# A change to a kernel

A Trainium2 kernel in raw Bass. Each change is traced through the code before it is run; then its result is given, and at the end why.

## The inputs

From the reference program:

~~~python
kernel_name = 'mk_pixart_seq_d2_seqx_r4_b3f794'
~~~

The reference program's inputs, by name, type and shape:

~~~text
x: float32 [2, 1024, 256]
cond_1024: float32 [2, 256]
ctx_1024: float32 [2, 154, 256]
L0_xcond_ln_gamma: float32 [256]
L0_xcond_ln_beta: float32 [256]
L0_xcond_Wq: float32 [256, 256]
L0_xcond_Wk: float32 [256, 256]
L0_xcond_Wv: float32 [256, 256]
L0_xcond_router_W: float32 [768, 3]
L0_xcond_router_b: float32 [3]
L0_xcond_e_w1: float32 [3, 768, 512]
L0_xcond_e_b1: float32 [3, 512]
L0_xcond_e_w2: float32 [3, 512, 256]
L0_xcond_e_b2: float32 [3, 256]
L0_xcond_gate_w1: float32 [768, 256]
L0_xcond_gate_b1: float32 [256]
L0_xcond_gate_w2: float32 [256, 256]
L0_xcond_gate_b2: float32 [256]
L0_xcond_out_w: float32 [256, 256]
L0_xcond_out_b: float32 [256]
L1_xcond_Wq: float32 [256, 256]
L1_xcond_bq: float32 [256]
L1_xcond_Wkv: float32 [256, 512]
L1_xcond_bkv: float32 [512]
L1_xcond_Wp: float32 [256, 256]
L1_xcond_bp: float32 [256]
L1_xcond_Wss_q: float32 [256, 512]
L1_xcond_bss_q: float32 [512]
L1_xcond_Wss_kv: float32 [256, 512]
L1_xcond_bss_kv: float32 [512]
~~~

## The kernel

This version passes the check below. Parts that the changes do not touch are left out, as marked.

~~~python
from contextlib import ExitStack
import concourse.bass as bass
from concourse import mybir
F32 = mybir.dt.float32
F32R = mybir.dt.float32r
ALU = mybir.AluOpType
ACT = mybir.ActivationFunctionType
AX = mybir.AxisListType
P = 128
BATCH, SEQ, D, CTX = 2, 1024, 256, 154
KC = D // P
TILE = 256
NSUB = TILE // P
TPB = SEQ // TILE
NT = BATCH * TPB
TAIL = CTX - P
EXPERTS, RH = 3, 512
ZCOLS = D + EXPERTS * RH
UCOLS = 256
NU = ZCOLS // UCOLS
HEADS, DH = 16, D // 16
PAIRS = HEADS // 2
GROUPS = HEADS // 4
STACK = 96
KROWS = STACK + 4
BROWS = STACK + 4
# ... lines 27 to 30 left out
ERING = 6
# ... lines 32 to 40 left out
C_ID, C_HEAD, C_ROW, C_PAIR, C_GROUP, C_SIGN, C_LOW, C_SEL = 0, 128, 130, 134, 136, 141, 142, 143
C_VEC = 151
BCOLS = 16
MROWS = STACK
# ... lines 45 to 47 left out
NCONST = C_RB + 4
def slot_heads():
    return [2 * (g + GROUPS * (i // 2)) + i % 2 for g in range(GROUPS) for i in range(4)]
def shape_constants(np):
# ... lines 52 to 58 left out
    c[STACK:KROWS, C_PAIR] = (1, 0, 1, 0)
    c[STACK:KROWS, C_PAIR + 1] = (0, 1, 0, 1)
# ... lines 61 to 63 left out
    c[STACK:BROWS, C_SIGN] = (-1, 1, 1, 1)
    for i in range(PAIRS):
        c[(i, 32 + i), C_SEL + i] = 1
    c[64:STACK, C_LOW] = 1
    c[STACK + 1, C_LOW] = 1
    return c
def packed(np, v):
# ... lines 71 to 82 left out
    contexts = np.zeros((BATCH, P, KC, 160), np.float32)
    tokens = np.zeros((P, BATCH, 2, D), np.float32)
    for b in range(BATCH):
# ... lines 86 to 108 left out
STEPS = {
# ... lines 110 to 137 left out
    "scalar": {
# ... lines 139 to 153 left out
        "route": ["pm", "pd"],
        "logit": ["ex"],
        "z": ["t"],
        "h": ["h"],
        "gate": ["g"],
        "xhat": ["xh"],
        "qx": ["x0", "x1"],
        "query": ["q0", "q1"],
        "row": ["h"],
        "score": ["e"],
        "raw": ["v"],
# ... lines 165 to 171 stand in the diff
        "vt": ["l"],
        "w2": ["l"],
        "cb": ["cb"],
        "silu": ["sc"],
        "group": ["b"],
        "mod": ["mod"],
        "bq": ["bq"],
        "keyn": ["var"],
        "key": ["k", "kh", "kl", "v", "vt"],
        "ln": ["var"],
        "att": ["t"],
# ... lines 183 to 201 left out
    "gpsimd": {
        "setup2": ["fill", "ones"],
# ... lines 204 to 214 left out
        "zero": ["h", "l0", "l1"],
# ... lines 216 to 283 left out
SETUP = {
# ... lines 285 to 290 left out
    "fill": (120.23, 120.27, 120.77, 120.82, 121.09, 121.76, 121.98, 127.05, 127.63, 128.86, 129.54, 129.71, 131.45, 131.47),
    "sel": 114.7, "unstack": 105, "bias2": (26.4, 26.7), "zero": 102.7,
# ... lines 293 to 295 left out
def schedule():
# ... lines 297 to 302 left out
    for name in ("setup", "load", "warm"):
# ... lines 304 to 321 left out
    for name in ("zero", "sel", "unstack"):
# ... lines 323 to 325 left out
    for i in range(FILLS):
        place(SETUP["fill"][i], ("fill", i))
    for t in range(NT):
# ... lines 329 to 349 left out
        for c in range(PAIRS):
# ... lines 351 to 375 left out
INSTANCE = {
# ... lines 377 to 381 left out
    "evac": lambda t, j: EXPERTS * t + j - 1, "most": lambda t, u: NSUB * PAIRS * t + u,
# ... lines 383 to 388 left out
def build(nc, a, out):
    with ExitStack() as ctx:
        def sem(name):
            return ctx.enter_context(nc.semaphore(name))
        def psum(name, shape):
            return ctx.enter_context(nc.psum_tensor(name, shape, F32))
        Z = psum("hidden_banks", [P, 2, 512])
# ... lines 396 to 402 left out
        def put(name, shape, dt=F32, offset=None):
            size = 4
            for n in shape[1:]:
                size *= n
            o = at[0] if offset is None else offset
            if offset is None:
                at[0] += (size + 31) // 32 * 32
            return nc.alloc_sbuf_tensor_at(name, shape, dt, offset=o)
# ... lines 411 to 418 left out
            return made + [start]
        CN = put("constants", [P, NCONST])
        ident = CN[:, C_ID:C_ID + P]
        GAM, BET, BQ0, BK = (CN[:, C_VEC + i:C_VEC + i + KC] for i in (V_GAMMA, V_BETA, V_BQ, V_BK))
        CO = CN[:, C_VEC + V_COND:C_VEC + V_COND + BATCH * KC].rearrange("p (b k) -> p k b", k=KC)
        B2T = CN[:, C_VEC + V_B2:C_VEC + V_B2 + EXPERTS * KC].rearrange("p (e k) -> p k e", k=KC)
        BSS = CN[:, C_VEC + V_BSS:C_VEC + V_BSS + 8]
        RW = CN[:, C_RW:C_RW + 18].rearrange("p (k e) -> p k e", e=EXPERTS)
        RB = CN[:, C_RB:C_RB + EXPERTS]
        weights_at = at[0]
        WNh = put("hidden_w_high", [P, KC, ZCOLS], F32R)
# ... lines 430 to 436 stand in the diff
        GWh = put("gate_out_high", [P, KC, D], F32R)
        GWl = put("gate_out_low", [P, KC, D], F32R)
        WQh = put("query_w_high", [P, KC, D], F32R)
        WQl = put("query_w_low", [P, KC, D], F32R)
        WPh = put("proj_w_high", [P, GROUPS, D], F32R)
        WPl = put("proj_w_low", [P, GROUPS, D], F32R)
        A = put("score_w", [P, BATCH, KC, CTX + EXPERTS])
# ... lines 444 to 450 stand in the diff
        BSEL = put("bias_rows", [P, 2 + EXPERTS], F32R)
        columns_at = at[0]
        B2G = put("second_bias_columns", [P, KC, P])
        COT = put("condition_silu", [P, KC, BATCH])
        MOD = put("modulation", [P, 8, BATCH])
        BQ = put("query_bias", [P, KC, BATCH])
        HALF = put("minus_half", [P, NSUB])
        ST0 = put("stats0", [P, NSUB, 6])
        MV0 = put("mean_var0", [P, NSUB, 2])
        RS0 = put("rstd0", [P, NSUB])
        ST1 = put("stats1", [P, NSUB, 6])
# ... lines 462 to 464 left out
        TC = put("condition_tanh", [P, KC, BATCH])
# ... lines 466 to 480 left out
        LT = [put(f"tail_rows{b}", [P, KC, 32]) for b in range(BATCH)]
# ... lines 482 to 485 left out
        keys1_at = keys_at + 4 * PAIRS * 2 * CTX
# ... lines 487 to 490 left out
        assert used1 <= keys1_at + 4 * PAIRS * 2 * CTX
# ... lines 492 to 503 left out
        PTh = put("probs_T_high", [P, 2, TILE], F32R)
        PTl = put("probs_T_low", [P, 2, TILE], F32R)
        PTD = put("probs_T_tail", [P, 2, TILE], F32R)
        EB = put("exps", [P, NSUB, CTX], offset=at[0])
        xhat_at = at[0]
        XH0 = put("x_hat0", [P, NSUB, D])
        NXf = put("normed", [P, KC, TILE])
        PB = put("probs", [P, NSUB, P + STACK])
        GWR, CBF, CBH, _ = run(hidden_at, [("gate_out_raw", [P, KC, D], F32), ("second_bias_full", [P, D], F32),
                                           ("second_bias_high", [P, D], F32R)])
        BR, BRH, BRL, _ = run(high_at, [("hidden_bias", [ZCOLS // BCOLS, BCOLS], F32), ("hidden_bias_high", [ZCOLS // BCOLS, BCOLS], F32R),
                                        ("hidden_bias_low", [ZCOLS // BCOLS, BCOLS], F32R)])
# ... lines 516 to 522 stand in the diff
            ("sums_spread", [P, GROUPS, TILE], F32), ("outs_high", [P, GROUPS, TILE], F32R),
            ("outs_low", [P, GROUPS, TILE], F32R)])
        SDL, AHL, ALL, _ = run(weights_at, [
            ("last_sums_spread", [P, GROUPS, TILE], F32), ("last_outs_high", [P, GROUPS, TILE], F32R),
            ("last_outs_low", [P, GROUPS, TILE], F32R)])
        DUP = put("outs_twice", [P, GROUPS, TILE], offset=outs_at - 4 * GROUPS * TILE)
        DUPL = put("last_outs_twice", [P, GROUPS, TILE], offset=weights_at + 2 * 4 * GROUPS * TILE)
        SDN, AHN, ALN, spare = run(weights_at + 4 * KC * ZCOLS, [
            ("next_sums_spread", [P, GROUPS, TILE], F32), ("next_outs_high", [P, GROUPS, TILE], F32R),
            ("next_outs_low", [P, GROUPS, TILE], F32R)])
        DUPN = put("next_outs_twice", [P, GROUPS, TILE], offset=spare - 4 * GROUPS * TILE)
        SUMF = put("last_sums_first", [P, TILE], offset=spare)
        assert spare + 4 * TILE <= weights_at + 2 * 4 * KC * ZCOLS
        QSL, RAWL, spare = run(experts_at, [
            ("last_query_stack", [STACK, PAIRS, TILE], F32R), ("last_outs_and_sums", [P, GROUPS, TILE], F32)])
# ... lines 538 to 541 left out
        NMS, SELT, SELB, after = run(weights_at + 2 * 4 * KC * ZCOLS + 4 * ZCOLS, [
            ("max_halves", [MROWS, 2, TILE], F32R), ("head_rows_of_tails", [MROWS, PAIRS // 2, P], F32R), ("head_rows", [MROWS, PAIRS], F32R)])
        assert after <= weights_at + 2 * 4 * KC * ZCOLS + 2 * 4 * ZCOLS
# ... lines 545 to 547 left out
        XH2, KX, K1, after = run(R1, [("x_hat2", [P, 2, D], F32), ("ctx_mod_T", [P, KC, 224], F32),
                                      ("keys1", [P, KC, KCOLS], F32)])
        keep = R1 + 3 * 4 * KC * TILE
        assert after <= keep
        KMH, KML, VTM, after = run(keep, [("keys1_high", [P, KC, 2, CTX], F32R), ("keys1_low", [P, KC, 2, CTX], F32R),
                                          ("tail_values", [P, D], F32)])
        assert after <= exps_at
        WPR = put("proj_w_raw", [P, GROUPS, D], offset=exps_at)
        at[0] = max(end1, end2)
        setup_at = at[0]
        CXL = put("context_tokens", [P, BATCH, 2, D])
        QL = put("queries_low", [P, KC, TILE], F32R, offset=at[0])
        WQR = put("query_w_raw", [P, KC, D])
        XH1, NMH, NML, _ = run(setup_at, [("x_hat1", [P, NSUB, D], F32), ("max_high", [HEADS, TILE], F32R),
# ... lines 562 to 568 stand in the diff
        def step_sem(engine, stage):
            made = sem(f"{engine}_{stage}")
            steps_of[id(made)] = STEPS[engine][stage]
            return made
        (tensor_cv, tensor_ck, tensor_fold, tensor_vw, tensor_vt, tensor_w2, tensor_cb, tensor_mod, tensor_bq,
         tensor_keyx, tensor_key, tensor_bias2, tensor_norm, tensor_att, tensor_prob, tensor_logit, tensor_z,
         tensor_p, tensor_qx, tensor_query, tensor_most, tensor_row, tensor_score, tensor_value, tensor_proj,
         tensor_last) = (
            step_sem("tensor", s) for s in STEPS["tensor"])
        (scalar_cv, scalar_ck, scalar_fold, scalar_gsplit, scalar_unit, scalar_vw, scalar_vt, scalar_w2,
         scalar_silu, scalar_split, scalar_keyx, scalar_bias2, scalar_norm, scalar_low, scalar_att,
         scalar_route, scalar_logit, scalar_z, scalar_h, scalar_gate, scalar_xhat, scalar_qx, scalar_query,
         scalar_row, scalar_score, scalar_raw, scalar_out) = (
            step_sem("scalar", s) for s in STEPS["scalar"])
        (vector_setup, vector_bias1, vector_fold, vector_vw, vector_vt, vector_w2, vector_cb, vector_silu,
# ... lines 584 to 591 left out
        vector_results = sem("vector_results")
        gpsimd_part = sem("gpsimd_part")
        small_loaded = sem("small_loaded")
        fold_loaded = [sem(f"fold{u}_loaded") for u in range(1, NU)]
        gate_w_loaded = sem("gate_w_loaded")
        first_loaded = [sem(f"first{i}_loaded") for i in range(3)]
        bias_placed = sem("bias_placed")
        x_loaded = [sem(f"x_slot{i}_loaded") for i in range(SLOTS)]
        unit_loaded = [sem(f"unit_ring{i}_loaded") for i in range(URING)]
        hidden_bias_loaded = sem("hidden_bias_loaded")
        out_w_loaded = sem("out_w_loaded")
        broadcasts_loaded = sem("broadcasts_loaded")
        modulation_w_loaded = sem("modulation_w_loaded")
        kv_w_loaded = sem("kv_w_loaded")
        context_tokens_loaded = sem("context_tokens_loaded")
        value_b_loaded = sem("value_b_loaded")
        query_w_loaded = sem("query_w_loaded")
        proj_low_made = sem("proj_low_made")
        proj_w_loaded = sem("proj_w_loaded")
        again_loaded = [sem(f"again_ring{i}_loaded") for i in range(2)]
        keys_placed = [sem(f"keys{b}_placed") for b in range(BATCH)]
        pair_placed = [sem(f"query_pairs{r}_placed") for r in range(GROUPS)]
        maxima_placed = sem("maxima_placed")
        last_keys_placed = sem("last_keys_placed")
        stored = sem("stored")
        def instance(key):
            if key[0] in INSTANCE:
                return INSTANCE[key[0]](*key[1:])
            return key[1]
        def upto(semaphore, key, step):
            names = steps_of[id(semaphore)]
            return instance(key) * len(names) + names.index(step) + 1
        ring_of = ring_users()
        class Count:
            n = 0
            def one(self):
                self.n += 1
                return 1
        for e in STEPS:
# ... lines 631 to 644 left out
        def raw(ap):
            return ap.bitcast(F32)
        def row_source(t, h):
            if t < LAST:
                return NMH[:, :], NML[:, :], HEADS
            return NMS[0:PAIRS, h, :], NMS[32:32 + PAIRS, h, :], PAIRS
# ... lines 651 to 660 left out
        def stack_of(t):
            return QSL if t == LAST else QS
# ... lines 663 to 676 left out
        def _(sp):
            def unit_load(u):
                if u >= URING:
                    sp.wait_ge(tensor_vw, upto(tensor_vw, ("vw", 0, u - URING), "m"))
                    sp.wait_ge(tensor_vt, upto(tensor_vt, ("vt", u - URING), "m"))
                    sp.wait_ge(gpsimd_unit, upto(gpsimd_unit, ("unit", u - URING), "l"))
                sp.dma_start(U[:, u % URING, :, :], a["units"][u]).then_inc(unit_loaded[u % URING], 16)
            def fold_load(u):
                sp.dma_start(W2T[:, u - 1, :, :], a["folds"][:, u - 1, :, :]).then_inc(fold_loaded[u - 1], 16)
            def load(key):
                sp.dma_start(FW0[:, :], a["first"][:, 0, :]).then_inc(first_loaded[0], 16)
                sp.dma_start(FW1[:, :], a["first"][:, 1, :]).then_inc(first_loaded[1], 16)
                sp.dma_start(CN[:, :], a["small"]).then_inc(small_loaded, 16)
                sp.dma_start(X[:, 0, :, :], tokens_of(a["x"], 0)).then_inc(x_loaded[0], 16)
# ... lines 691 to 696 stand in the diff
                        row = STACK + 2 + i
                        sp.dma_start(raw(VWD[row:row + 1, b, :]), raw(part[:, :])).then_inc(bias_placed, 16)
                unit_load(2)
                sp.dma_start(OW[:, :, :], a["out_w"]).then_inc(out_w_loaded, 16)
                sp.dma_start(GWR[:, :, :], a["gate_out"]).then_inc(gate_w_loaded, 16)
                sp.dma_start(CBF[0:32, :], a["gate_rows"]).then_inc(broadcasts_loaded, 16)
                sp.dma_start(OB[:, :], a["out_b"].partition_broadcast(P)).then_inc(broadcasts_loaded, 16)
                unit_load(3)
                fold_load(1)
                unit_load(4)
                fold_load(2)
# ... lines 708 to 721 left out
                        sp.wait_ge(tensor_vw, upto(tensor_vw, ("vw", 0, u), "m"))
                        sp.wait_ge(tensor_vt, upto(tensor_vt, ("vt", u), "m"))
                        sp.wait_ge(gpsimd_unit, upto(gpsimd_unit, ("unit", u), "l"))
                    sp.dma_start(WPR[:, :, :], a["proj_w"]).then_inc(proj_w_loaded, 16)
                    return
                sp.wait_ge(tensor_mod, upto(tensor_mod, ("mod", MODS - 1), "mod"))
                for t in range(2, SLOTS):
                    sp.dma_start(X[:, t, :, :], tokens_of(a["x"], t)).then_inc(x_loaded[t], 16)
            def pair_keys(key):
                b = key[1]
                sp.wait_ge(vector_key, upto(vector_key, key, "kl"))
# ... lines 733 to 740 stand in the diff
                                     raw(part[32 * r:32 * r + 32, :, :, :])).then_inc(keys_placed[b], 16)
            def stack(key):
                t, r = key[1:]
                sp.wait_ge(vector_query, upto(vector_query, ("query", t), "q1"))
                if t == LAST:
                    sp.wait_ge(tensor_p, upto(tensor_p, ("p", LAST, NU - 1), "p"))
                elif t:
                    sp.wait_ge(tensor_score, upto(tensor_score, ("score", t - 1, 3 * r + 2), "s"))
                else:
                    sp.wait_ge(keys_placed[1], 16 * (3 * GROUPS + 1))
                    sp.wait_ge(vector_key, upto(vector_key, ("key", 1), "vt"))
                for j, part in enumerate((QH, QL, QH)):
                    sp.dma_start(raw(stack_of(t)[32 * j:32 * j + 32, 2 * r:2 * r + 2, :]),
                                 raw(part[32 * r:32 * r + 32, :, :])).then_inc(pair_placed[r], 16)
            def row(key):
                t, h = key[1:]
                if t == LAST:
                    return
                sp.wait_ge(vector_row, upto(vector_row, key, "l"))
                high, low, rows = row_source(t, h)
                for j in range(2):
                    for i, part in enumerate((high, low)):
                        dst = STACK + 2 * i + j
                        sp.dma_start(raw(QS[dst:dst + 1, :, :]), raw(part[rows // 2 * j:rows // 2 * j + rows // 2, :])).then_inc(
                            maxima_placed, 16)
            def unstack(key):
                sp.wait_ge(gpsimd_zero, upto(gpsimd_zero, key, "l1"))
                for r in range(GROUPS):
                    rows = slice(32 * r, 32 * r + 32)
                    sp.dma_start(raw(LKH[rows, :, r, :]), raw(KS[1][0:32, 2 * r:2 * r + 2, :, :].rearrange("p f j n -> p f (j n)"))).then_inc(
                        last_keys_placed, 16)
                    for f in range(KC):
                        sp.dma_start(raw(LKL[f][rows, r, :]),
                                     raw(KS[1][64:STACK, 2 * r + f, :, :].rearrange("p j n -> p (j n)"))).then_inc(last_keys_placed, 16)
# ... lines 775 to 795 left out
            parts = {"load": load, "late": late, "stack": stack, "row": row, "proj": proj, "last": last, "reload": reload, "again": again, "key": pair_keys, "unstack": unstack}
# ... lines 797 to 800 left out
        def _(act):
            def setup(key):
# ... lines 803 to 806 left out
            def context_v(key):
                b = key[1]
                act.wait_ge(tensor_cv, upto(tensor_cv, key, "v"))
                act.wait_ge(vector_setup, upto(vector_setup, ("setup", 0), "fill"))
# ... lines 811 to 825 left out
                u = key[1]
                act.wait_ge(unit_loaded[u % URING], 16 * (u // URING + 1))
                nc.scalar.copy(WNh[:, :, unit_columns(u)], U[:, u % URING, 0:KC, :]).then_inc(scalar_unit, 1)
            def gate_split(key):
                act.wait_ge(gate_w_loaded, 16)
                nc.scalar.copy(GWh[:, :, :], GWR[:, :, :]).then_inc(scalar_gsplit, 1)
            def context_w(key):
                b, u = key[1:]
                act.wait_ge(tensor_vw, upto(tensor_vw, key, "m"))
                if b:
                    act.wait_ge(tensor_z, upto(tensor_z, ("z", AGAIN, u), "z"))
                nc.scalar.copy(VWh[:, unit_columns(u)], w_bank(b, u)).then_inc(scalar_vw, 1)
# ... lines 838 to 843 stand in the diff
                    nc.scalar.copy(VWD[0:32, b, unit_columns(u)], tail).then_inc(scalar_vt, 1)
                act.wait_ge(scalar_vt, upto(scalar_vt, key, "h1"))
                nc.scalar.copy(VWD[32:64, :, unit_columns(u)], raw(VWD[0:32, :, unit_columns(u)])).then_inc(scalar_vt, 1)
            def w2(key):
                u = key[1]
                act.wait_ge(tensor_w2, upto(tensor_w2, key, "m"))
                nc.scalar.mul(W2h[:, 2 * (u - 1):2 * u, :], halves(V0[:, :]), 0.25).then_inc(scalar_w2, 1)
            def split(key):
                high, full, loaded = ((WQh, WQR, query_w_loaded), (WPh, WPR, proj_w_loaded))[key[1]]
                act.wait_ge(loaded, 16)
                nc.scalar.copy(high[:, :, :], full[:, :, :]).then_inc(scalar_split, 1)
            def expert_bias(key):
                i = key[1]
                act.wait_ge(tensor_bias2, upto(tensor_bias2, key, "m"))
                if i:
                    nc.scalar.copy(BX3[:, :], V0[:, 0:D]).then_inc(scalar_bias2, 1)
                    return
                act.wait_ge(keys_placed[1], 16 * (3 * GROUPS + 1))
                act.wait_ge(vector_key, upto(vector_key, ("key", 1), "vt"))
                nc.scalar.copy(BX[:, :, :], halves(V0[:, :])).then_inc(scalar_bias2, 1)
            def keyx(key):
                b = key[1]
                act.wait_ge(tensor_keyx, upto(tensor_keyx, key, "t"))
                act.wait_ge(vector_mod, upto(vector_mod, ("mod", MODS - 1), "mod"))
                act.wait_ge(tensor_vt, upto(tensor_vt, ("vt", NU - 1), "m"))
                act.wait_ge(gpsimd_unit, upto(gpsimd_unit, ("unit", NU - 1), "l"))
                for m in range(KC):
                    nc.scalar.activation(KX[:, m, 0:CTX], S[:, 0, 160 * m:160 * m + CTX], ACT.Identity,
                                         scale=MOD[:, 4 + m, b:b + 1], bias=MOD[:, 6 + m, b:b + 1])
                    nc.scalar.activation(KX[:, m, CTX:CTX + TAIL], S[:, 0, 160 * m + P:160 * m + CTX], ACT.Identity,
                                         scale=MOD[:, 4 + m, b:b + 1], bias=MOD[:, 6 + m, b:b + 1]).then_inc(scalar_keyx, 1)
            def norm(key):
# ... lines 876 to 894 left out
            def route(key):
# ... lines 896 to 900 left out
                nc.scalar.copy(PTD[0:STACK, t % 2, :], H[0:STACK, TILE:2 * TILE]).then_inc(scalar_route, 1)
# ... lines 902 to 970 left out
            def score(key):
                t, w = key[1:]
                if w >= ERING:
                    act.wait_ge(tensor_value, upto(tensor_value, ("value", t, (w - ERING) // 3), "v"))
# ... lines 975 to 979 left out
                nc.scalar.activation(E[:, w % ERING, :], S[:, ring_of[key][0], :], ACT.Exp).then_inc(scalar_score, 1)
# ... lines 981 to 993 left out
            parts = {"setup": setup, "silu": silu, "cv": context_v, "ck": context_k, "fold": fold, "gsplit": gate_split, "unit": unit, "vw": context_w, "vt": context_tail,
# ... lines 995 to 1001 left out
        def _(dve):
# ... lines 1003 to 1007 left out
                dve.wait_ge(vector_results, results.n)
                for s, rows in chunks:
                    v.bn_aggr(mean_var[0:rows, s, :], stats[0:rows, s, :]).then_inc(vector_results, results.one())
                dve.wait_ge(vector_results, results.n)
                v.tensor_scalar(mean_var[:, :, 1], mean_var[:, :, 1], EPS, None, ALU.add).then_inc(own_sem, 1)
            tokens = [(s, P) for s in range(NSUB)]
            def split_low(dst, full, high):
                return v.tensor_tensor(dst, full, raw(high), ALU.subtract)
            def setup(key):
                v.memset(PB[:, :, :], 0.0).then_inc(vector_setup, 1)
                v.memset(HALF[:, :], -0.5)
# ... lines 1019 to 1024 stand in the diff
                dve.wait_ge(vector_results, results.n)
                split_low(BRL[:, :], BR[:, :], BRH[:, :]).then_inc(vector_bias1, 1)
            def silu(key):
                dve.wait_ge(scalar_silu, upto(scalar_silu, key, "tc"))
                v.scalar_tensor_tensor(out=COT[:, :, :], in0=TC[:, :, :], scalar=1.0, in1=CO[:, :, :],
                                       op0=ALU.add, op1=ALU.mult).then_inc(vector_silu, 1)
# ... lines 1031 to 1039 stand in the diff
                v.memset(B2G[:, :, 0:32], 0.0)
                v.tensor_copy(B2G[:, :, 32:P].rearrange("p k (e n) -> p k e n", e=EXPERTS),
                              B2T[:, :, :].unsqueeze(3).to_broadcast([P, KC, EXPERTS, 32])).then_inc(vector_group, 1)
            def mod(key):
                i = key[1]
                m = slice(2 * i, 2 * i + 2)
                dve.wait_ge(tensor_mod, upto(tensor_mod, key, "mod"))
                dve.wait_ge(vector_group, upto(vector_group, ("group", 0), "b"))
                v.scalar_tensor_tensor(out=MOD[:, m, :], in0=S[:, i % 2, 0:2 * BATCH].rearrange("p (m b) -> p m b", m=2),
                                       scalar=0.5, in1=BSS[:, m].unsqueeze(2).to_broadcast([P, 2, BATCH]),
                                       op0=ALU.mult, op1=ALU.add).then_inc(vector_mod, 1)
            def query_bias(key):
# ... lines 1052 to 1055 left out
                v.tensor_tensor(BQ[:, :, :], S[:, 1, 0:KC * BATCH].rearrange("p (f b) -> p f b", f=KC),
                                BQ0[:, :].unsqueeze(2).to_broadcast([P, KC, BATCH]), ALU.add).then_inc(vector_bq, 1)
            def fold(key):
                b = key[1]
                if b == 0:
                    dve.wait_ge(small_loaded, 16)
                    dve.wait_ge(vector_setup, upto(vector_setup, ("setup", 0), "fill"))
# ... lines 1063 to 1065 left out
                v.tensor_copy(VRF[0:STACK, 1, 0:EXPERTS], S[0:STACK, 0, 4:4 + EXPERTS]).then_inc(vector_results, results.one())
# ... lines 1067 to 1070 left out
                split_low(VRC[64:STACK, b, 1, 0:4], VRF[64:STACK, 1, :], VRC[64:STACK, b, 1, 0:4]).then_inc(vector_fold, 1)
# ... lines 1072 to 1076 left out
            def context_tail(key):
                u = key[1]
                rows = slice(STACK, STACK + 2)
                for b in range(BATCH):
                    tail, anchor = tail_bank(u)[32 * b:32 * b + 32, 0:UCOLS], tail_bank(u)[64 + 32 * b:66 + 32 * b, 0:UCOLS]
                    dve.wait_ge(scalar_vt, upto(scalar_vt, key, f"h{b}"))
                    v.tensor_tensor(VWD[64:STACK, b, unit_columns(u)], tail, raw(VWD[0:32, b, unit_columns(u)]), ALU.subtract)
                    last = v.scalar_tensor_tensor(out=VWD[rows, b, unit_columns(u)], in0=anchor, scalar=CN[rows, C_LOW:C_LOW + 1],
                                                  in1=raw(VWD[rows, b, unit_columns(u)]), op0=ALU.mult, op1=ALU.subtract)
# ... lines 1086 to 1091 left out
            def bias_out(key):
# ... lines 1093 to 1100 left out
                v.scalar_tensor_tensor(out=CB[:, :], in0=raw(CBH[:, :]), scalar=CN[:, C_HEAD:C_HEAD + 1], in1=CBF[:, :],
# ... lines 1102 to 1110 left out
            def pair_keys(key):
# ... lines 1112 to 1120 left out
                else:
                    dve.wait_ge(keys_placed[0], 16 * (3 * GROUPS + 1))
# ... lines 1123 to 1129 left out
                for f in range(KC):
                    for j in range(2):
                        last = v.tensor_scalar(KMH[:, f, j, :], K1[:, f, P * j:P * j + CTX], CN[:, C_HEAD + j:C_HEAD + j + 1],
# ... lines 1133 to 1135 left out
                for f in range(KC):
                    for j in range(2):
                        last = v.scalar_tensor_tensor(out=KML[:, f, j, :], in0=K1[:, f, P * j:P * j + CTX],
                                                      scalar=CN[:, C_HEAD + j:C_HEAD + j + 1],
# ... lines 1140 to 1146 left out
                for i in range(2):
                    last = v.tensor_scalar(VT[b][:, i::2, 0:DH], VTM[:, :].rearrange("p (h r) -> p h r", r=DH)[:, i::2, :],
                                           CN[:, C_ROW + i:C_ROW + i + 1], None, ALU.mult)
# ... lines 1150 to 1154 left out
            def att(key):
# ... lines 1156 to 1162 left out
                v.tensor_tensor(LG[:, :, :], bank[:, :, CTX:CTX + EXPERTS],
                                RC[:, b, :].unsqueeze(1).to_broadcast([P, NSUB, EXPERTS]), ALU.add).then_inc(vector_att, 1)
# ... lines 1165 to 1168 left out
            def route(key):
# ... lines 1170 to 1172 left out
                split_low(PTD[32:64, t % 2, :], H[32:64, TILE:2 * TILE], PTD[32:64, t % 2, :]).then_inc(vector_route, 1)
# ... lines 1174 to 1260 left out
            def most(key):
# ... lines 1262 to 1264 left out
                first, step = (c, PAIRS) if t < LAST else (8 * (c // 4) + c % 4, 4)
# ... lines 1266 to 1295 left out
            def outs_low(key):
# ... lines 1297 to 1300 left out
                v.scalar_tensor_tensor(out=both[:, g, :], in0=raw(high[:, g, :]), scalar=CN[:, C_HEAD + 1:C_HEAD + 2], in1=twice[:, g, :],
# ... lines 1302 to 1311 left out
            parts = {"setup": setup, "bias1": hidden_bias, "silu": silu, "group": groups, "fold": fold,
                     "vw": context_w, "vt": context_tail, "w2": w2, "cb": bias_out, "mod": mod, "bq": query_bias, "keyn": keyn, "key": pair_keys, "ln": ln,
# ... lines 1314 to 1320 left out
        def _(pool):
# ... lines 1322 to 1324 left out
            def setup_values(key):
                p = nc.gpsimd
                p.memset(MV2[:, :, :], 1.0)
                for b in range(BATCH):
# ... lines 1329 to 1333 left out
                for b in range(BATCH):
                    for g in range(GROUPS):
                        p.memset(VA[b][:, 4 * g:4 * g + 4, DH + 4 * g:DH + 4 * g + 4], 1.0)
                        last = p.tensor_copy(VT[b][:, 4 * g:4 * g + 4, DH + 4 * g:DH + 4 * g + 4],
                                             CN[:, C_ROW:C_ROW + 4].unsqueeze(2).to_broadcast([P, 4, 4]))
# ... lines 1339 to 1375 left out
            def select(key):
# ... lines 1377 to 1379 left out
                p.tensor_copy(SELB[:, :], CN[0:MROWS, C_SEL:C_SEL + PAIRS])
                for j in range(2):
                    first = C_SEL + PAIRS // 2 * j
                    last = p.tensor_copy(SELT[:, :, 64 * j:64 * j + 64],
                                         CN[0:MROWS, first:first + PAIRS // 2].unsqueeze(2).to_broadcast([MROWS, PAIRS // 2, 64]))
# ... lines 1385 to 1408 left out
            def prob(key):
# ... lines 1410 to 1413 left out
                else:
                    pool.wait_ge(vector_setup, upto(vector_setup, ("setup", 0), "fill"))
                scale = SM0[:, 2, :].unsqueeze(2)
                nc.gpsimd.tensor_tensor(PB[:, :, 0:P], EB[:, :, 0:P], scale.to_broadcast([P, NSUB, P]), ALU.mult)
                nc.gpsimd.tensor_tensor(PB[:, :, P:P + STACK].rearrange("p s (j n) -> p s j n", j=3)[:, :, :, 0:TAIL],
                                        EB[:, :, P:CTX].unsqueeze(2).to_broadcast([P, NSUB, 3, TAIL]),
                                        scale.unsqueeze(3).to_broadcast([P, NSUB, 3, TAIL]), ALU.mult).then_inc(gpsimd_prob, 1)
            def split(key):
# ... lines 1422 to 1428 left out
                nc.gpsimd.tensor_scalar(low_[:, :, :], full[:, :, :], CN[:, C_HEAD:C_HEAD + 1], None, ALU.mult).then_inc(gpsimd_split, 1)
# ... lines 1430 to 1443 left out
            parts = {"setup2": setup_values, "gsplit": gate_split, "unit": unit, "split": split, "keyn": keyn, "ln": ln, "norm": norm, "prob": prob,
                     "low": low, "h": hidden, "qn": qn, "zero": zeros, "sel": select, "sum": sums}
# ... lines 1446 to 1449 left out
        def _(pe):
            mm = nc.tensor.matmul
            def exact(out_, left, right, start, stop, skip=False):
                (lh, ll), (rh, rl) = left, right
                mm(out_, lh, rh, start=start, stop=False, skip_group_check=skip)
                mm(out_, ll, rh, start=False, stop=False, skip_group_check=skip)
                return mm(out_, lh, rl, start=False, stop=stop, skip_group_check=skip)
            def plain(out_, pairs):
                for i, (l, r) in enumerate(pairs):
                    last = mm(out_, l, r, start=(i == 0), stop=(i == len(pairs) - 1))
# ... lines 1460 to 1465 left out
            def warm_up(key):
                pe.wait_ge(vector_setup, upto(vector_setup, ("setup", 0), "zero"))
                for _ in range(WARM):
                    mm(halves(Z[:, 1, :])[:, :, 0:P], PB[:, 0, 0:P], PB[:, :, 0:P], start=True, stop=True)
# ... lines 1470 to 1480 left out
            def fold(key):
# ... lines 1482 to 1496 left out
                plain(S[:, 0, 8:8 + EXPERTS], [(CO[:, k, b:b + 1].to_broadcast([P, P]), RW[:, 2 * KC + k, :])
# ... lines 1498 to 1514 left out
            def context_tail(key):
# ... lines 1516 to 1522 left out
                for k in range(KC):
                    for b in range(BATCH):
                        mm(tail_bank(u)[32 * b:32 * b + 32, 0:UCOLS], LT[b][:, k, :], U[:, u % URING, KC + k, :],
                           start=(k == 0), stop=(k == KC - 1))
                    for b in range(BATCH):
                        last = mm(tail_bank(u)[64 + 32 * b:96 + 32 * b, 0:UCOLS], CO[:, k, b:b + 1].to_broadcast([P, 32]),
# ... lines 1529 to 1547 left out
            def mod(key):
# ... lines 1549 to 1557 left out
                for j in range(2):
                    m = 2 * (i % 2) + j
                    last = plain(S[:, i % 2, BATCH * j:BATCH * j + BATCH],
                                 [(WSS[:, w, k, P * m:P * m + P], COT[:, k, :]) for k in range(KC)])
                last.then_inc(tensor_mod, 1)
            def query_bias(key):
# ... lines 1564 to 1566 left out
                for f in range(KC):
                    last = plain(S[:, 1, BATCH * f:BATCH * f + BATCH],
                                 [(WQR[:, k, P * f:P * f + P], MOD[:, 2 + k, :]) for k in range(KC)])
                last.then_inc(tensor_bq, 1)
            def keyx(key):
# ... lines 1572 to 1576 left out
                for k in range(KC):
                    pe.transpose(S[:, 0, 160 * k:160 * k + P], XH2[:, 0, P * k:P * k + P], ident)
                    last = pe.transpose(S[:, 0, 160 * k + P:160 * k + CTX], XH2[0:TAIL, 1, P * k:P * k + P],
                                        CN[0:TAIL, C_ID:C_ID + TAIL])
                last.then_inc(tensor_keyx, 1)
            def pair_keys(key):
# ... lines 1583 to 1596 left out
            def expert_bias(key):
# ... lines 1598 to 1602 left out
                for j in range(2 - i):
                    e = 1 + 2 * i + j
                    last = mm(V0[:, D * j:D * j + D], BSEL[:, e:e + 1].to_broadcast([P, P]), CB[:, :], start=True, stop=True)
# ... lines 1606 to 1628 left out
            def prob(key):
                t = key[1]
                pe.wait_ge(gpsimd_prob, upto(gpsimd_prob, key, "p"))
                for s in range(NSUB):
                    pe.transpose(H[:, P * s:P * s + P], PB[:, s, 0:P], ident)
                    last = pe.transpose(H[0:STACK, TILE + P * s:TILE + P * s + P], PB[:, s, P:P + STACK], ident)
                last.then_inc(tensor_prob, 1)
            def logit(key):
                t = key[1]
                b = t // TPB
                pe.wait_ge(vector_route, upto(vector_route, ("route", t), "dl"))
                for s in range(NSUB):
                    c = slice(P * s, P * s + P)
                    mm(H[:, 8 * s:8 * s + 8], PTh[:, t % 2, c], VRC[:, b, 0, :], start=(s == 0), stop=False, skip_group_check=True)
                    mm(H[:, 8 * s:8 * s + 4], PTl[:, t % 2, c], VRC[:, b, 0, 0:4], start=False, stop=False, skip_group_check=True)
                    last = mm(H[:, 8 * s:8 * s + 4], PTD[0:STACK, t % 2, c], VRC[0:STACK, b, 1, 0:4], start=False, stop=True,
                              skip_group_check=True)
                last.then_inc(tensor_logit, 1)
            def hidden_half(t, u, i):
                c = slice(UCOLS * u + P * i, UCOLS * u + P * i + P)
                half = Z[:, hidden_bank(t, u), TILE * i:TILE * i + TILE]
                for m in range(KC):
# ... lines 1651 to 1657 stand in the diff
                if u == 0:
                    pe.wait_ge(gpsimd_low, upto(gpsimd_low, ("low", t), "n"))
                    pe.wait_ge(vector_route, upto(vector_route, ("route", t), "dl"))
                if t == 0:
                    pe.wait_ge(gpsimd_unit, upto(gpsimd_unit, ("unit", u), "l"))
                    pe.wait_ge(vector_vw, upto(vector_vw, ("vw", 0, u), "l"))
                    pe.wait_ge(vector_vt, upto(vector_vt, ("vt", u), "l"))
                    if u == 0:
                        pe.wait_ge(vector_group, upto(vector_group, ("group", 0), "b"))
                        pe.wait_ge(bias_placed, 16 * 2 * BATCH)
                elif t == AGAIN + 1:
# ... lines 1669 to 1677 left out
            def second(key):
# ... lines 1679 to 1695 left out
                for i in range(2):
                    wh, wl = (GWh[:, i, :], GWl[:, i, :]) if u == 0 else (W2h[:, 2 * (u - 1) + i, :], W2l[:, 2 * (u - 1) + i, :])
                    for s in range(NSUB):
# ... lines 1699 to 1702 left out
                        if u % 2 == 0 and i == 1 and (t < PLAIN or u == 0):
                            last = mm(bank, BSEL[:, j:j + 1].to_broadcast([P, P]), CB[:, :], start=False, stop=True, skip_group_check=True)
# ... lines 1705 to 1742 left out
            def most(key):
# ... lines 1744 to 1752 left out
                if u == 0 and t % TPB == 0:
                    pe.wait_ge(keys_placed[b], 16 * (3 * GROUPS + 1))
# ... lines 1755 to 1761 left out
                else:
                    mm(bank, QS[0:STACK, c, P * s:P * s + P],
                       KS[b][0:STACK, c, :, :].rearrange("p j n -> p (j n)"), start=True, stop=True).then_inc(tensor_most, 1)
            def row(key):
                t, h = key[1:]
                rows = row_source(t, h)[2]
                pe.wait_ge(vector_most, upto(vector_most, ("most", t, NSUB * PAIRS * (h + 1) // parts_of(t) - 1), "s"))
                ring_free(key)
                for s in range(NSUB):
                    last = pe.transpose(S[0:rows, ring_of[key][0], P * s:P * s + P], MX[:, s, rows * h:rows * h + rows], ident)
                last.then_inc(tensor_row, 1)
            def score(key):
                t, w = key[1:]
                b = t // TPB
                g, i = divmod(w, 3)
                if t == LAST:
                    if w % (SCORES // 2) == 0:
                        pe.wait_ge(vector_row, upto(vector_row, ("row", LAST, w // (SCORES // 2)), "l"))
                    if i == 0:
                        pe.wait_ge(pair_placed[g], 16 * 3 * (t + 1))
                elif w == 0:
                    pe.wait_ge(maxima_placed, 16 * 4 * (t + 1))
                ring_free(key)
                for j in range(2):
                    c = 2 * g + (i if i < 2 else j)
                    k0 = (P * j + 2 * TAIL * j) if i < 2 else LAST_TAIL
                    left = KS[b][:, c, :, :].rearrange("p j n -> p (j n)")[:, k0:k0 + P]
                    bank = S[:, ring_of[key][0], TILE * j:TILE * j + TILE]
                    if t < LAST:
                        last = mm(bank, left, QS[:, c, :], start=True, stop=True)
                        continue
                    mm(bank, left[0:STACK, :], QSL[:, c, :], start=True, stop=False)
                    k = c % 4 + 4 * j
                    maxima = SELB[:, k:k + 1].to_broadcast([MROWS, P]) if i < 2 else SELT[:, c % 4, :]
                    last = mm(bank, maxima, NMS[:, g // 2, :], start=False, stop=True)
                last.then_inc(tensor_score, 1)
            def value(key):
# ... lines 1799 to 1811 left out
                for i in range(4):
                    mm(V0[32 * i:32 * i + 32, TILE * (g % 2):TILE * (g % 2) + TILE], VA[b][:, 4 * g + i, :],
                       E[:, (w + i // 2) % ERING, TILE * (i % 2):TILE * (i % 2) + TILE], start=True, stop=False)
                for i in range(4):
                    last = mm(V0[32 * i:32 * i + 32, TILE * (g % 2):TILE * (g % 2) + TILE], VT[b][:, 4 * g + i, :],
                              E[:, (w + 2) % ERING, TILE * (i // 2):TILE * (i // 2) + TILE], start=False, stop=True)
                last.then_inc(tensor_value, 1)
            def proj_part(t, s, groups):
                both = out_tiles(t)[2]
                c = slice(P * s, P * s + P)
                for g in groups:
                    mm(proj_bank(t, s), both[:, g, c], WPh[:, g, :], start=(g == 0), stop=False)
                    last = mm(proj_bank(t, s), both[:, g, c], WPl[:, g, :], start=False, stop=(g == GROUPS - 1))
                    if g == 0:
                        mm(proj_bank(t, s), BSEL[:, 1 + EXPERTS:2 + EXPERTS].to_broadcast([P, P]), CB[:, :], start=False, stop=False)
# ... lines 1827 to 1848 left out
            def fill(key):
                if key[1] == 0:
                    pe.wait_ge(vector_evac, upto(vector_evac, ("evac", LAST, EXPERTS), "o"))
                for _ in range(4):
                    mm(O[:, 0:TILE], WPh[:, 0, 0:P], WPh[:, 0, :], start=True, stop=True)
            parts = {"warm": warm_up, "fill": fill, "cv": context_v, "ck": context_k, "fold": fold, "vw": context_w, "vt": context_tail, "w2": w2, "cb": bias_out, "mod": mod, "bq": query_bias,
                     "keyx": keyx, "key": pair_keys, "bias2": expert_bias, "norm": norm, "att": att, "prob": prob, "logit": logit,
# ... lines 1856 to 1860 left out
def kernel(**inputs):
# ... lines 1862 to 1869 left out
    out = nc.dram_tensor("out", (BATCH, SEQ, D), F32, kind="ExternalOutput").ap()
# ... lines 1871 to 1873 left out
~~~

## The check

Each version is built for the chip and then run in the instruction-level simulator with its race detector on. The run must end, and the outputs must be finite and agree with the reference within bounds. A version can fail by a data race, a semaphore race, a deadlock, NaN or inf, wrong values, a read of memory that it has not written, or a refusal by the build. The simulator fills memory that was never written with NaN and refuses most reads of bytes that still belong to an earlier tile.

## Change 1, to the kernel above

~~~diff
--- before.py
+++ after.py
@@ -165,7 +165,7 @@
         "out": ["h"],
     },
     "vector": {
-        "setup": ["zero", "fill"],
+        "setup": ["zero", "fill", "pad"],
         "bias1": ["b"],
         "fold": ["VR", "RC"],
         "vw": ["l"],
@@ -430,7 +430,7 @@
         WNl = put("hidden_w_low", [P, KC, ZCOLS], F32R)
         VWh = put("context_w_high", [P, ZCOLS], F32R)
         VWl = put("context_w_low", [P, ZCOLS], F32R)
-        VWD = put("context_w_tail", [BROWS, BATCH, ZCOLS], F32R)
+        VWD = put("context_w_tail", [P, BATCH, ZCOLS], F32R)
         experts_at = at[0]
         W2h = put("expert_out_high", [P, 2 * (NU - 1), D], F32R)
         W2l = put("expert_out_low", [P, 2 * (NU - 1), D], F32R)
@@ -444,7 +444,7 @@
         VRC = put("router_context", [P, BATCH, 2, 8], F32R)
         RC = put("router_const", [P, BATCH, EXPERTS])
         keys_at = at[0]
-        KS = [put(f"pair_keys{b}", [KROWS, PAIRS, 2, CTX], F32R) for b in range(BATCH)]
+        KS = [put(f"pair_keys{b}", [P, PAIRS, 2, CTX], F32R) for b in range(BATCH)]
         VA = [put(f"head_values{b}", [P, HEADS, 2 * DH]) for b in range(BATCH)]
         VT = [put(f"head_values_tail{b}", [P, HEADS, 2 * DH]) for b in range(BATCH)]
         CB = put("second_bias", [P, D], F32R)
@@ -516,7 +516,7 @@
         R1 = at[0]
         QH, XQh, XQl, QS, E, RAW, SUM, end1 = run(R1, [
             ("queries_high", [P, KC, TILE], F32R), ("query_in_high", [P, KC, TILE], F32R), ("query_in_low", [P, KC, TILE], F32R),
-            ("query_stack", [KROWS, PAIRS, TILE], F32R), ("exp_ring", [P, ERING, 512], F32),
+            ("query_stack", [P, PAIRS, TILE], F32R), ("exp_ring", [P, ERING, 512], F32),
             ("outs_and_sums", [P, GROUPS, TILE], F32), ("sums", [P, TILE], F32)])
         exps_at = R1 + 3 * 4 * KC * TILE + 4 * PAIRS * TILE
         SD, AH, AL, outs_at = run(exps_at, [
@@ -562,7 +562,7 @@
                                           ("max_low", [HEADS, TILE], F32R)])
         bias_at = at[0]
         BV = put("value_bias_row", [P, D])
-        PP = put("pair_rows", [KROWS, 2, CTX], F32R)
+        PP = put("pair_rows", [P, 2, CTX], F32R)
         BX = put("expert_bias", [P, 2, D], offset=bias_at)
         BX3 = put("expert_bias3", [P, D], offset=columns_at)
         steps_of = {}
@@ -691,6 +691,7 @@
                 sp.dma_start(SCW2[:, :, :], a["query_score_w"]).then_inc(first_loaded[2], 16)
                 unit_load(0)
                 unit_load(1)
+                sp.wait_ge(vector_setup, upto(vector_setup, ("setup", 0), "pad"))
                 sp.wait_ge(vector_bias1, upto(vector_bias1, ("bias1", 0), "b"))
                 for i, part in enumerate((BRH, BRL)):
                     for b in range(BATCH):
@@ -733,8 +734,8 @@
                 sp.wait_ge(vector_group, upto(vector_group, ("group", 0), "b"))
                 if b:
                     sp.wait_ge(tensor_w2, upto(tensor_w2, ("w2", NU - 1), "m"))
-                sp.dma_start(raw(KS[b][STACK:KROWS, :, :, :]),
-                             raw(PP[STACK:KROWS, :, :]).unsqueeze(1).to_broadcast([KROWS - STACK, PAIRS, 2, CTX])).then_inc(keys_placed[b], 16)
+                sp.dma_start(raw(KS[b][STACK:P, :, :, :]),
+                             raw(PP[STACK:P, :, :]).unsqueeze(1).to_broadcast([P - STACK, PAIRS, 2, CTX])).then_inc(keys_placed[b], 16)
                 for r in range(GROUPS):
                     for j, part in enumerate((KMH, KMH, KML)):
                         sp.dma_start(raw(KS[b][32 * j:32 * j + 32, 2 * r:2 * r + 2, :, :]),
@@ -838,6 +839,8 @@
             def context_tail(key):
                 u = key[1]
                 act.wait_ge(tensor_vt, upto(tensor_vt, key, "m"))
+                if u == 0:
+                    act.wait_ge(vector_setup, upto(vector_setup, ("setup", 0), "pad"))
                 for b in range(BATCH):
                     tail, anchor = tail_bank(u)[32 * b:32 * b + 32, 0:UCOLS], tail_bank(u)[64 + 32 * b:66 + 32 * b, 0:UCOLS]
                     nc.scalar.copy(VWD[STACK:STACK + 2, b, unit_columns(u)], anchor)
@@ -1019,6 +1022,7 @@
                 for b in range(BATCH):
                     v.memset(LT[b][:, :, :], 0.0)
                 v.memset(VRF[:, :, :], 0.0).then_inc(vector_setup, 1)
+                v.memset(raw(VWD[STACK:P, :, :]), 0.0).then_inc(vector_setup, 1)
             def hidden_bias(key):
                 dve.wait_ge(hidden_bias_loaded, 16)
                 v.tensor_copy(BRH[:, :], BR[:, :]).then_inc(vector_results, results.one())
@@ -1031,9 +1035,9 @@
             def groups(key):
                 dve.wait_ge(small_loaded, 16)
                 dve.wait_ge(vector_setup, upto(vector_setup, ("setup", 0), "fill"))
-                v.tensor_copy(PTD[STACK:BROWS, :, :], CN[STACK:BROWS, C_SIGN:C_SIGN + 1].unsqueeze(2).to_broadcast([BROWS - STACK, 2, TILE]))
+                v.tensor_copy(PTD[STACK:P, :, :], CN[STACK:P, C_SIGN:C_SIGN + 1].unsqueeze(2).to_broadcast([P - STACK, 2, TILE]))
                 for j in range(2):
-                    v.tensor_copy(PP[STACK:KROWS, j, :], CN[STACK:KROWS, C_PAIR + j:C_PAIR + j + 1].to_broadcast([KROWS - STACK, CTX]))
+                    v.tensor_copy(PP[STACK:P, j, :], CN[STACK:P, C_PAIR + j:C_PAIR + j + 1].to_broadcast([P - STACK, CTX]))
                 scales = BSS[:, :].rearrange("p (w i m) -> p w i m", w=2, i=2)[:, :, 0, :]
                 v.tensor_scalar(scales, scales, 1.0, None, ALU.add)
                 v.tensor_copy(BSEL[:, :], CN[:, C_GROUP:C_GROUP + 2 + EXPERTS])
@@ -1651,7 +1655,7 @@
                     exact(half, (WNh[:, m, c], WNl[:, m, c]), (NXh[:, t % 2, m, :], NXl[:, t % 2, m, :]), m == 0, False)
                 b = t // TPB
                 exact(half, (VWh[:, c], VWl[:, c]), (PTh[:, t % 2, :], PTl[:, t % 2, :]), False, False)
-                return mm(half, VWD[0:BROWS, b, c], PTD[0:BROWS, t % 2, :], start=False, stop=True)
+                return mm(half, VWD[:, b, c], PTD[:, t % 2, :], start=False, stop=True)
             def hidden_first(key):
                 t, u = key[1:]
                 g = NU * t + u
~~~

### Trace

1. The hunks, in order.
- `STEPS["vector"]["setup"]` gains a third step "pad"; semaphore `vector_setup`.
- `VWD` grows from `BROWS` = 100 to `P` = 128 partitions.
- `KS[b]` grows from `KROWS` = 100 to 128 partitions.
- `QS` ("query_stack") grows from 100 to 128 partitions.
- `PP` grows from 100 to 128 partitions.
- `load` on SP waits for "pad" before the bias DMAs into `VWD` rows 98, 99.
- `pair_keys` on SP copies `PP[96:128]` into `KS[b][96:128]` instead of rows 96:100; semaphore `keys_placed[b]`.
- `context_tail` on ScalarE waits for "pad" at `u == 0`.
- `setup` on VectorE gains `v.memset(raw(VWD[STACK:P, :, :]), 0.0)` with an increment of `vector_setup`.
- `groups` writes `PTD[96:128]` and `PP[96:128]` from `CN[96:128]`.
- `hidden_half` contracts `VWD[:, b, c]` with `PTD[:, t % 2, :]` over 128 partitions instead of 100.

2. Does the space change? `put` forms `size` from `shape[1:]` only, so dim 0 does not enter any offset. The part of `run` that is printed does not show its size rule, but `exps_at = R1 + 3 * 4 * KC * TILE + 4 * PAIRS * TILE` counts bytes per partition: 6144 + 8192. Offsets stay as they were.

3. Do the counts on `vector_setup` still match? The instance of `("setup", 0)` is 0, so `upto` gives zero = 1, fill = 2, pad = 3. The increments stand on the memsets of `PB`, `VRF` and now `VWD`: three, in that order. Older waits on 1 and 2 keep their values. The new memset has no wait in front of it, so the new waits on SP and ScalarE cannot close a cycle through VectorE `setup`.

4. The new memset and its neighbours. It starts at partition 96 and covers 32 partitions, an fp32 view of SBUF, 2 × 1792 elements per partition (`ZCOLS` = 256 + 1536). The instruction before it writes `VRF`, a different tensor. The value 0.0 is exact in any float format; whether the build objects to a plain fp32 write of bytes that a matmul reads as `F32R`, the Trainium skill does not say. It remains a small open risk.

5. Who else writes `VWD[96:128]`? SP writes rows 98 and 99 (`row = STACK + 2 + i`) after its new wait for 3. ScalarE writes rows 96:98 in `context_tail` after its wait for 3 at `u == 0`; trips u = 1 to 6 follow on the same queue behind that wait. VectorE's `context_tail` rewrites rows 96:98 after `dve.wait_ge(scalar_vt, ... f"h{b}")`, which lies behind ScalarE's wait. All three writers are ordered after the memset.

6. The wider read in `hidden_half`. `VWD` rows 100:128 come from the memset. TensorE waits at t == 0 for `vector_vt` step "l", which is reached through `scalar_vt`, itself behind "pad". `PTD` rows 96:128 come from `groups`, awaited by `pe.wait_ge(vector_group, ... "b")` at t == 0, u == 0. Rows 0:96 of `PTD` are written by `route`, unchanged. The extra terms are `VWD` zeros times `CN[100:128, C_SIGN]`; `CN[:, :]` is loaded whole, and the printed constant sets only `c[STACK:BROWS, C_SIGN]`. Zero times a loaded finite value adds nothing, so this matmul is sound.

7. `PP` and `KS`. `groups` fills `PP[96:128, j, :]` from `CN[96:128, C_PAIR + j]`; the printed lines set rows 96:100 only, and the initial value of `c` is in lines left out. SP waits for `vector_group` "b" before the DMA. The DMA count per batch is still 1 + 3 × 4 = 13, matching `16 * (3 * GROUPS + 1)` = 208. So `KS[b]` is written on all 128 rows: 0:96 by the twelve DMAs, 96:128 by the broadcast. `PP` lies after `BV` at `bias_at` + 1024 bytes and is overlaid by `BX` (2048 bytes), whose writer waits for `keys_placed[1]` ≥ 208, covering the wider read.

8. Which reads grow without a changed line? In `score`: `left = KS[b][:, c, :, :]...[:, k0:k0 + P]` and, for `t < LAST`, `mm(bank, left, QS[:, c, :], start=True, stop=True)`. Both use the full partition slice. Before the change the contraction was 100 rows; now it is 128 rows on both operands, so the shapes agree and the build has no mismatch to refuse. `most` reads `QS[0:STACK]` and the last tile reads `left[0:STACK, :]` with `QSL`; those do not grow.

9. Who writes `QS[100:128]`? `stack` writes `stack_of(t)[32 * j:32 * j + 32, 2 * r:2 * r + 2, :]` for j = 0, 1, 2: rows 0:96. `row` writes `dst = STACK + 2 * i + j`: j = 0 gives 96, 98; j = 1 gives 97, 99. The diff adds a memset for `VWD` only. No printed line writes rows 100:128 under the name `QS`, and the passing version could not have, since the tensor then ended at row 100. First trip t = 0, w = 0: g = 0, i = 0, c = 0, j = 0, k0 = 0; the matmul reads `QS[0:128, 0, 0:256]`, bytes R1 + 6144 to R1 + 7168 on every partition, after only `maxima_placed` ≥ 64 and `ring_free`.

10. What do those bytes hold? `keep = R1 + 3 * 4 * KC * TILE` = R1 + 6144 is the start of `QS`. There lie `KMH` (2 × 2 × 154 × 4 = 2464 bytes), `KML` (2464) and `VTM` (1024), all on 128 partitions, ending at R1 + 12096. `QS` column block c spans 1024 bytes. So c = 0, 1 read `KMH` data on rows 100:128; c = 2 (8192 to 9216) reads `KMH` and `KML`; c = 5 (11264 to 12288) reads `VTM` up to 12096; c = 6 and 7 (12288 to 14336) lie beyond `VTM`. The first trip therefore reads bytes last written under the name "keys1_high", an earlier tensor's data.

11. Is that read also a race? `stack` at t = 0 waits for `keys_placed[1]` ≥ 208 and `vector_key` ("key", 1) "vt" before its DMAs, and `most` and `row` lie between those DMAs and `maxima_placed`. The last writes of `KMH`, `KML` and `VTM` precede the read by that chain, so the fault is one of ownership, not of order.

12. If the stale read at c = 0 were let through as finite data times zero rows of `KS`, the trip w = 9 (g = 3, i = 0, c = 6) would read rows 100:128 at R1 + 12288. If those bytes were never written, they would hold NaN, and 0 × NaN is NaN. Setup tensors declared in lines left out may overlay that range; this is not visible. Either way rows 100:128 of `QS` are never written as `QS`.

13. Weighing. Steps 2 to 7 close: `VWD`, `PTD`, `PP` and `KS` are padded and ordered. `QS` was widened without padding, and its widened read is certain on every schedule. The first such read, at t = 0, w = 0, touches bytes that still belong to `KMH`, ahead of the c = 6 read. The forecast is a refused read of another tensor's data in `score`; NaN through c = 6 and 7 ranks second, and a build objection to the fp32 memset third.

Verdict before the run: it reads memory that it has not written, or goes out of bounds (chance of passing: 7 in 100).

### Result

The version read memory that it had not written, or went out of bounds.

~~~text
RuntimeError: Attempt to read data for sbuf tensor query_stack_133 (id: 90) accessed memory that's potentially conflicting with
  - keys1_high_164 (line 410, 
~~~

## Trying a fix

Steps 8 to 10 found it: the widened `score` read of "query_stack" takes rows 100:128, never written as `QS`, at the start of "keys1_high". Nothing changed there but dim 0 and the full slices. The rest of the printed message is a cut line number.

~~~diff
--- before.py
+++ after.py
@@ -751,4 +751,7 @@
                     sp.wait_ge(keys_placed[1], 16 * (3 * GROUPS + 1))
                     sp.wait_ge(vector_key, upto(vector_key, ("key", 1), "vt"))
+                    if r == 0:
+                        sp.dma_start(raw(QS[KROWS:P, :, :].rearrange("p (b c) n -> p b (c n)", b=BATCH)),
+                                     raw(VWD[KROWS:P, :, 0:PAIRS // BATCH * TILE])).then_inc(keys_placed[1], 16)
                 for j, part in enumerate((QH, QL, QH)):
                     sp.dma_start(raw(stack_of(t)[32 * j:32 * j + 32, 2 * r:2 * r + 2, :]),
@@ -1785,4 +1788,6 @@
                         pe.wait_ge(pair_placed[g], 16 * 3 * (t + 1))
                 elif w == 0:
+                    if t == 0:
+                        pe.wait_ge(keys_placed[1], 16 * (3 * GROUPS + 2))
                     pe.wait_ge(maxima_placed, 16 * 4 * (t + 1))
                 ring_free(key)
~~~

One DMA copies 2 x 1024 zeros per row from `VWD` into `QS[100:128]` after the waits that already free these bytes. SP issues it after `keys_placed[1]` has reached 208, so older waits stay sound; `score` waits for 224. No space is added. The risks are a left-out setup tensor over the pad rows of `VWD`, a left-out use of `keys_placed[1]`, and a later widened read that the first stop hid. Chance of passing: 80 in 100.

The patched version passed the check.

The pass confirms that rows 100:128 of `QS` needed a write of their own. The patch cures that; it was not run on a chip. The added wait orders `score` after the new DMA, which `maxima_placed` does not count. No padding is given up, and no printed line shows another place to mend. "a cut line number" is wrong: in "line 410" the number is whole, and it stands with `keys1_high`. The full slices in `score` are unchanged lines; only the rows that they reach grew.

## Why change 1 failed

The deciding rule is the checker's, stated in the check: most reads of bytes that still belong to an earlier tensor are refused, and this matmul's read is one of them. Before the change the full slice `QS[:, c, :]` ended at row 100, and `stack` and `row` wrote every row below that.

Harm on a chip is unclear. Finite `KMH` data adds nothing if rows 100:128 of `KS` are zero, which rests on left-out lines.

The trace in hindsight. Steps 8 to 10 decided it and hold. Step 12 names w = 9, but w = 7 (c = 5) already passes `VTM`'s end at R1 + 12096. That NaN path was not shown by a run; the patched version does not have it, since its DMA covers all 8 blocks. Step 4's doubt is settled for the build: the fp32 memset was accepted and stays in the patched version, which also copies its zeros. Left-out lines carried step 2 (`run`'s size rule), steps 6 and 7 (initial value of `c`), step 8 (other branch of `most`), step 11 (waits in `most`) and step 12 (overlaying tensors).

To carry over. When a tensor's partition count grows, list every unchanged full slice such as `QS[:, c, :]` that now reads more rows, and find the write of those rows under that name. Zero rows in the other matmul operand do not excuse the read: most reads of bytes that still belong to an earlier tensor are refused, and bytes never written hold NaN in the simulator, which a zero factor does not remove.
